# A change to a kernel

A Trainium2 kernel in Tile for eight cores. Each change is traced through the code before it is run; then its result is given, and at the end why.

## The inputs

From the reference program:

~~~python
kernel_name = 'mk_adj_preln_d2_adj_r2_c40eba'
_drawn_inputs = setup_float32
def setup_float32(seed: int=0):
    np.random.seed(seed)
    _w = jnp.asarray
    def _rec_inputs():
        import jax
        import jax.numpy as jnp
        _gk = jax.random.key(0)
        x = -0.0002037 + 1 * jax.random.normal(jax.random.fold_in(_gk, 1), (5000, 128), jnp.float32)
        _a = jax.random.bernoulli(jax.random.fold_in(_gk, 2), 0.0032, (5000, 5000))
        _af = _a.astype(jnp.float32)
        adj = _af
        return (x, adj)
    x, adj = _rec_inputs()
    def _L0_gnn_setup():
        import jax, jax.numpy as jnp
        import numpy as np
        N = 5000
        F = 128
        C = 16
        AL = 0.1
        EPS = 1e-12
        key = jax.random.key(0)
        k1, k2, k3, k4 = jax.random.split(key, 4)
        A = (jax.random.uniform(k1, (N, N)) > 0.99).astype(jnp.float32)
        x = jax.random.normal(k2, (N, F), dtype=jnp.float32)
        h0 = jax.random.normal(k3, (N, F), dtype=jnp.float32)
        labels = jax.random.randint(k4, (N,), 0, C)
        y = jax.nn.one_hot(labels, C, dtype=jnp.float32)
        return {'input': x, 'A': A, 'h0': h0, 'y': y}
    _L0_gnn_all = _L0_gnn_setup()
    _L0_gnn_in = {k: v for k, v in _L0_gnn_all.items() if k in ('h0', 'y')}
    del _L0_gnn_all
    def _L1_gnn_setup():
        import jax, jax.numpy as jnp
        import numpy as np
        N = 4096
        D = 128
        ALPHA = 0.2
        NEG_INF = -9000000000000000.0
        key = jax.random.key(0)
        k1, k2, k3, k4, k5, k6 = jax.random.split(key, 6)
        inputs = jax.random.normal(k1, (N, D), dtype=jnp.float32)
        adj = (jax.random.uniform(k2, (N, N)) < 32.0 / N).astype(jnp.float32)
        adj = jnp.maximum(adj, jnp.eye(N, dtype=jnp.float32))
        cmt_weight = jax.random.uniform(k3, (N, 1), dtype=jnp.float32)
        W = jax.random.normal(k4, (D, D), dtype=jnp.float32) * (1.0 / np.sqrt(D))
        a1 = jax.random.normal(k5, (D, 1), dtype=jnp.float32) * 0.1
        a2 = jax.random.normal(k6, (D, 1), dtype=jnp.float32) * 0.1
        return {'inputs': inputs, 'adj': adj, 'cmt_weight': cmt_weight, 'W': W, 'a1': a1, 'a2': a2}
    _L1_gnn_all = _L1_gnn_setup()
    _L1_gnn_in = {k: v for k, v in _L1_gnn_all.items() if k in ('cmt_weight', 'W', 'a1', 'a2')}
    del _L1_gnn_all
    return {'x': x, 'adj': adj, 'L0_gnn_h0': _L0_gnn_in['h0'], 'L0_gnn_y': _L0_gnn_in['y'], 'L1_gnn_cmt_weight': _L1_gnn_in['cmt_weight'], 'L1_gnn_W': _L1_gnn_in['W'], 'L1_gnn_a1': _L1_gnn_in['a1'], 'L1_gnn_a2': _L1_gnn_in['a2']}
def setup_float32(seed=0):
    import zlib
    import numpy as np
    out = dict(_drawn_inputs(seed))
    spreads = {}
    factors = {'L1_gnn_a1': 3.676}
    for name, (base, spread) in spreads.items():
        noise = np.random.default_rng([zlib.crc32(name.encode()), seed]).standard_normal(out[name].shape)
        drawn = base * np.exp(spread * noise) if base else spread * noise
        out[name] = jnp.asarray(drawn.astype(out[name].dtype))
    for name, factor in factors.items():
        out[name] = (out[name] * factor).astype(out[name].dtype)
    return out
def setup_inputs():
    return {k: jnp.asarray(v).astype(jnp.bfloat16) for k, v in setup_float32(0).items()}
~~~

## The kernel

This version passes the check below.

~~~python
import math
from contextlib import ExitStack
import concourse.bass as bass
from concourse import mybir
from concourse.masks import make_identity
AF = mybir.ActivationFunctionType
ALU = mybir.AluOpType
AX = mybir.AxisListType
BF = mybir.dt.bfloat16
F32 = mybir.dt.float32
U16 = mybir.dt.uint16
ET = mybir.EngineType
N, D, C = 5000, 128, 16
NT, NB, P = 40, 5, 128
NR = 8
OWN = NB * P
LAST = N - OWN
JL = NT - NB
DUP = NT * P - N
PW = 136
HW_ = PW // 2
F0 = 40.0
RMAX = math.exp(0.8 * F0)
FSAFE = 39.0
EPS = 1e-5
TINY = 1e-30
RW = 64
E1 = 3
def input_shard_spec():
    return {}
def kernel(tc, ins, outs):
    nc = tc.nc
    V, S, G, T = nc.vector, nc.scalar, nc.gpsimd, nc.tensor
    x, adj, h0, y = ins["x"], ins["adj"], ins["L0_gnn_h0"], ins["L0_gnn_y"]
    W, a1, a2 = ins["L1_gnn_W"], ins["L1_gnn_a1"], ins["L1_gnn_a2"]
    out = outs[0]
    pid = nc.partition_id()
    base = nc.s_assert_within(pid * OWN - (pid // 7) * DUP, 0, LAST,
                              skip_runtime_bounds_check_because="4480 - 120 is the largest value, at pid 7")
    def rows(t):
        return t[bass.ds(base, OWN), :].rearrange("(b p) f -> p b f", p=P)
    with (
        tc.sbuf_pool(name="cst", bufs=1) as cst,
        tc.sbuf_pool(name="big", bufs=1) as big,
        tc.sbuf_pool(name="sml", bufs=2) as sml,
        tc.tile_pool(name="drm", bufs=1, space=bass.MemoryType.DRAM) as drm,
        ExitStack() as late,
        ExitStack() as early,
    ):
        xs = big.tile([P, NB, D], BF, name="xs")
        hown = cst.tile([P, NB, D], BF, name="hown")
        at = big.tile([P, NB, NT, P], BF, name="at")
        ph1 = early.enter_context(tc.sbuf_pool(name="ph1", bufs=1))
        h = ph1.tile([P, NT, D], BF, name="h")
        yt = cst.tile([P, NT, 32], BF, name="yt")
        wn = cst.tile([P, D], BF, name="wn")
        av = cst.tile([P, 2], BF, name="av")
        h0s = cst.tile([P, NB, D], BF, name="h0s")
        V.memset(yt[:], 0.0)
        mk = big.tile([P, NT, NB, P], BF, name="mk")
        an = mk[:].rearrange("p t b i -> p (t b i)")[:, NT * OWN - N:NT * OWN]
        with tc.manual_schedule(engines={ET.SP}):
            nc.sync.dma_start(out=xs[:], in_=rows(x))
            nc.sync.dma_start(out=yt[:, 0:JL, 0:C], in_=y[0:LAST + DUP, :].rearrange("(t p) c -> p t c", p=P))
            nc.sync.dma_start(out=yt[:, JL:NT, 0:C], in_=y[LAST:N, :].rearrange("(t p) c -> p t c", p=P))
            for lo, hi in ((0, 2048), (2048, N)):
                nc.sync.dma_start(out=an[:, lo:hi], in_=adj[bass.ds(base, P), lo:hi])
        G.dma_start(out=wn[:], in_=W[:, :])
        G.dma_start(out=av[:, 0:1], in_=a2[:, :])
        G.dma_start(out=av[:, 1:2], in_=a1[:, :])
        S.preload_act_table_set("natural_log_exp_and_others")
        def load_at(b):
            for lo, hi, c in ((0, JL, 0), (JL, NT, LAST)):
                nc.sync.dma_start_transpose(out=at[:, b, lo:hi, :], in_=adj[bass.ds(base + b * P, P), c:c + (hi - lo) * P])
        ident = cst.tile([P, P], BF, name="ident")
        tn = cst.tile([P, P], BF, name="tn")
        V.memset(tn[:], TINY * N / P)
        wide = cst.tile([P, 4 * P], BF, name="wide")
        V.memset(wide[:], 1.0)
        onesb = wide[:, 0:P]
        epst = cst.tile([P, 1], F32, name="epst")
        V.memset(epst[:], EPS)
        lnc = cst.tile([P, 2], F32, name="lnc")
        V.memset(lnc[:, 0:1], math.log(0.8))
        V.memset(lnc[:, 1:2], math.log(0.2))
        negone = cst.tile([P, 1], F32, name="negone")
        V.memset(negone[:], -1.0)
        val = cst.tile([P, NT], BF, name="val")
        V.memset(val[:], 1.0)
        V.memset(val[0:DUP, JL:JL + 1], 0.0)
        vdup = cst.tile([P, RW], BF, name="vdup")
        V.memset(vdup[:], 1.0)
        V.memset(vdup[0:DUP, :], 0.0)
        vown = cst.tile([P, NB], F32, name="vown")
        V.tensor_copy(out=vown[:], in_=val[:, bass.ds(pid * NB, NB)])
        y4 = cst.tile([P, 10, P], BF, name="y4")
        own4 = cst.tile([P, NB, P], BF, name="own4")
        wcat = cst.tile([P, D + 2], BF, name="wcat")
        xh = cst.tile([P, NB, D], F32, name="xh")
        x1 = cst.tile([P, NB, D], F32, name="x1")
        x1p = cst.tile([P, NB, D], F32, name="x1p")
        x1d = drm.tile([NB * P, D], F32, name="x1d")
        payf = [cst.tile([P, n, HW_], F32, name=f"payf{k}") for k, n in enumerate((E1, NB - E1))]
        every = [big.tile([P, NR, n, HW_], F32, name=f"every{k}") for k, n in enumerate((E1, NB - E1))]
        for t in payf:
            V.memset(t[:], 0.0)
        rrow = cst.tile([P, NB, P], BF, name="rrow")
        safe = cst.tile([1, 1], mybir.dt.int32, name="safe")
        fin = [cst.tile([P, n, D], BF, name=f"fin{k}") for k, n in enumerate((3, 2))]
        free = at[:].rearrange("p b t i -> p (b t i)")
        gath = [free[:, 0:3072].rearrange("p (r b f) -> p r b f", r=NR, f=D),
                free[:, 3072:5120].rearrange("p (r b f) -> p r b f", r=NR, f=D)]
        gv = free[:, 5120:11520].rearrange("p (k n) -> p k n", n=NB * P)
        xwv = free[:, 11520:19200].rearrange("p (k n) -> p k n", n=NB * P)
        rlv = free[:, 19200:25600].rearrange("p (k n) -> p k n", n=NB * P)
        with tc.psum_pool(name="psA", bufs=1) as psA, tc.psum_pool(name="psS", bufs=1) as psS:
            def y_prep():
                for q0, q1 in ((0, 8), (8, 10)):
                    tp = psA.tile([P, 8, P], BF, name="acc", bufs=3)
                    for q in range(q0, q1):
                        T.transpose(tp[:, q - q0, :], yt[:, 4 * q:4 * q + 4, :].rearrange("p a c -> p (a c)"), ident[:])
                    S.activation(out=y4[:, q0:q1, :], in_=tp[:, 0:q1 - q0, :], func=AF.Copy)
                yown = cst.tile([P, NB, 4, 32], BF, name="yown")
                V.tensor_copy(out=yown[:], in_=yt[:, bass.ds(pid * NB, NB), None, :].to_broadcast([P, NB, 4, 32]))
                tp = psA.tile([P, 8, P], BF, name="acc", bufs=3)
                for b in range(NB):
                    T.transpose(tp[:, b, :], yown[:, b, :, :].rearrange("p a c -> p (a c)"), ident[:])
                S.activation(out=own4[:], in_=tp[:, 0:NB, :], func=AF.Copy)
            def w_prep():
                tp = psA.tile([P, 8, P], BF, name="acc", bufs=3)
                T.transpose(tp[:, 0, :], wn[:], ident[:])
                wt = cst.tile([P, P], BF, name="wt")
                V.tensor_copy(out=wt[:], in_=tp[:, 0, :])
                tpf = psA.tile([P, 2], F32, name="acc", bufs=3)
                T.matmul(tpf[:], lhsT=wt[:], rhs=av[:], start=True, stop=True)
                V.tensor_copy(out=wcat[:, 0:D], in_=wn[:])
                V.tensor_copy(out=wcat[:, D:D + 2], in_=tpf[:])
                T.matmul(tpf[0:1, 0:1], lhsT=wcat[:, D:D + 1], rhs=wcat[:, D:D + 1], start=True, stop=True)
                V.tensor_scalar(out=safe[:], in0=tpf[0:1, 0:1], scalar1=FSAFE * FSAFE / D, scalar2=None, op0=ALU.is_le)
            def a_prep(q):
                tp = psA.tile([P, 8, P], BF, name="acc", bufs=3)
                for k in range(8):
                    j = 8 * q + k
                    c = j * P if j < JL else LAST + (j - JL) * P
                    T.transpose(tp[:, k, :], an[:, c:c + P], ident[:])
                V.tensor_copy(out=at[:, 0, 8 * q:8 * q + 8, :], in_=tp[:])
            def warm(n):
                wm = psA.tile([P, 512], F32, name="acc", bufs=3)
                for _ in range(n):
                    T.matmul(wm[:, 0:P], lhsT=ident[:], rhs=onesb, start=True, stop=True)
            def ln_own():
                st = sml.tile([P, NB, 6], F32, name="st")
                for t in range(NB):
                    V.bn_stats(out=st[:, t, :], in_=xs[:, t, :])
                mv = sml.tile([P, 4, NB], F32, name="mv")
                s, d, m2, _ = (mv[:, k, :] for k in range(4))
                V.tensor_tensor(out=d, in0=st[:, :, 1], in1=st[:, :, 4], op=ALU.subtract)
                V.tensor_tensor(out=m2, in0=st[:, :, 2], in1=st[:, :, 5], op=ALU.add)
                V.tensor_tensor(out=s, in0=st[:, :, 1], in1=st[:, :, 4], op=ALU.add)
                V.tensor_tensor(out=d, in0=d, in1=d, op=ALU.mult)
                V.scalar_tensor_tensor(out=m2, in0=d, scalar=32.0, in1=m2, op0=ALU.mult, op1=ALU.add)
                rs = sml.tile([P, NB], F32, name="rs")
                S.activation(out=rs[:], in_=m2, func=AF.Ln, scale=1.0 / D, bias=epst[:])
                S.activation(out=rs[:], in_=rs[:], func=AF.Exp, scale=-0.5)
                V.tensor_tensor(out=rs[:], in0=rs[:], in1=vown[:], op=ALU.mult)
                nmr = sml.tile([P, NB], F32, name="nmr")
                V.scalar_tensor_tensor(out=nmr[:], in0=s, scalar=-0.5, in1=rs[:], op0=ALU.mult, op1=ALU.mult)
                for t in range(NB):
                    if t < 3:
                        V.tensor_scalar(out=hown[:, t, :], in0=xs[:, t, :], scalar1=rs[:, t:t + 1],
                                        scalar2=nmr[:, t:t + 1], op0=ALU.mult, op1=ALU.add)
                    else:
                        S.activation(out=hown[:, t, :], in_=xs[:, t, :], func=AF.Relu,
                                     scale=rs[:, t:t + 1], bias=nmr[:, t:t + 1])
                V.tensor_scalar(out=hown[:, 0:3, :], in0=hown[:, 0:3, :], scalar1=0.0, scalar2=None, op0=ALU.max)
            LAG = 3
            WARM = 5
            FILL = (8, 8, 8, 4)
            THIRDS = ((0, 3, 6), (3, 6, 18), (6, 10, 32))
            tiles = {}
            rsums = psA.tile([P, 8, RW], F32, name="rsums")
            def scores(b, t, mid=lambda: None):
                q0, q1, _ = THIRDS[t]
                ss = ph1.tile([P, 16, P], BF, name="ss", bufs=LAG + 3)
                ab = ph1.tile([P, 16, P], BF, name="ab", bufs=LAG + 1)
                tiles[b, t] = ss, ab
                sp = [psS.tile([P, 2, 4, P], F32, name=f"sp{k}") for k in range(2)]
                def half(k):
                    for q in range(q0, q1):
                        for g in range(2):
                            o = 64 * k + 32 * g
                            T.matmul(sp[k][:, g, q - q0, :], lhsT=y4[o:o + 32, q, :], rhs=own4[o:o + 32, b, :],
                                     start=True, stop=True, tile_position=(o, 0))
                    S.activation(out=ss[:, 0:4 * (q1 - q0), :].rearrange("p (q g) i -> p g q i", g=4)[:, 2 * k:2 * k + 2, :, :],
                                 in_=sp[k][:, :, 0:q1 - q0, :], func=AF.Copy)
                half(0)
                mid()
                half(1)
            def share(b, t):
                q0, q1, p0 = THIRDS[t]
                return q0, q1, p0 + 4 * (b == NB - 1 and t == 2)
            def mult(b, t):
                q0, q1, p0 = share(b, t)
                ss, ab = tiles[b, t]
                n, k = 4 * (q1 - q0), p0 - 4 * q0
                G.tensor_tensor(out=ss[:, k:n, :], in0=ss[:, k:n, :], in1=at[:, b, p0:4 * q1, :], op=ALU.mult)
                V.tensor_tensor(out=ss[:, 0:k, :], in0=ss[:, 0:k, :], in1=at[:, b, 4 * q0:p0, :], op=ALU.mult)
            def absol(b, t):
                q0, q1, _ = THIRDS[t]
                ss, ab = tiles[b, t]
                n = 4 * (q1 - q0)
                V.tensor_scalar(out=ab[:, 0:n, :].bitcast(U16), in0=ss[:, 0:n, :].bitcast(U16),
                                scalar1=0x7FFF, scalar2=None, op0=ALU.bitwise_and)
            def prod(b, t):
                q0, q1, _ = THIRDS[t]
                ss, ab = tiles[b, t]
                if t == 0:
                    tiles[b] = psA.tile([P, 512], F32, name="acc", bufs=3)
                for j in range(4 * q0, 4 * q1):
                    T.matmul(tiles[b][:, 0:D], lhsT=ss[:, j - 4 * q0, :], rhs=h[:, j, :], start=(j == 0), stop=(j == NT - 1))
            def rowsum(b, t):
                q0, q1, _ = THIRDS[t]
                ss, ab = tiles[b, t]
                for j in range(4 * q0, 4 * q1):
                    T.matmul(rsums[:, b, :], lhsT=ab[:, j - 4 * q0, :], rhs=vdup[:] if j == JL else onesb[:, 0:RW], start=(j == 0), stop=(j == NT - 1))
            def chain(b):
                cb, rsum = tiles[b], rsums[:, b, :]
                acc = cb[:, 0:D]
                wp = cb[:, D:2 * D + 2]
                usum = cb[:, 2 * D + 2:2 * D + 3]
                ztp = cb[:, 264:264 + P // 2].bitcast(BF)
                ri = sml.tile([P, 1], F32, name="ri", bufs=3)
                st = sml.tile([P, 6], F32, name="st2", bufs=3)
                mv = sml.tile([P, 2], F32, name="mv2", bufs=3)
                rs = sml.tile([P, 1], F32, name="rs2", bufs=3)
                rs8 = sml.tile([P, 2], F32, name="rs8", bufs=3)
                ln = sml.tile([P, 1], F32, name="ln", bufs=3)
                rsb = sml.tile([P, 1], BF, name="rsb", bufs=3)
                z = sml.tile([P, D], BF, name="z", bufs=3)
                zt = sml.tile([P, P], BF, name="zt", bufs=3)
                r = sml.tile([P, 1], F32, name="r", bufs=3)
                dd = sml.tile([P, 1], F32, name="dd", bufs=3)
                dg = sml.tile([P, P], BF, name="dg", bufs=NB)
                pk, bb = (0, b) if b < E1 else (1, b - E1)
                pay = payf[pk][:].bitcast(BF)
                pf = payf[pk][:, bb, D // 2 + 1:D // 2 + 4]
                def s0():
                    V.tensor_scalar(out=ri[:], in0=rsum[:, 0:1], scalar1=1e-12, scalar2=1.0 / 0.9, op0=ALU.max, op1=ALU.mult)
                def s1():
                    V.reciprocal(out=ri[:], in_=ri[:])
                def s2():
                    V.scalar_tensor_tensor(out=x1[:, b, :], in0=acc, scalar=ri[:], in1=xh[:, b, :],
                                           op0=ALU.mult, op1=ALU.add)
                    nc.sync.dma_start(out=x1d[b * P:(b + 1) * P, :], in_=x1[:, b, :])
                def s3():
                    V.bn_stats(out=st[:], in_=x1[:, b, :])
                def s4():
                    V.bn_aggr(out=mv[:], in_=st[:])
                def s4a():
                    S.activation(out=ln[:], in_=mv[:, 1:2], func=AF.Ln, bias=epst[:])
                    S.activation(out=rs[:], in_=ln[:], func=AF.Exp, scale=-0.5)
                    S.activation(out=rs8[:, 0:1], in_=ln[:], func=AF.Exp, scale=-0.5, bias=lnc[:, 0:1])
                    S.activation(out=rs8[:, 1:2], in_=ln[:], func=AF.Exp, scale=-0.5, bias=lnc[:, 1:2])
                    if b > 0:
                        S.activation(out=rsb[:], in_=ln[:], func=AF.Exp, scale=-0.5)
                def s5():
                    V.tensor_scalar(out=z[:], in0=x1[:, b, :], scalar1=mv[:, 0:1], scalar2=0.0, op0=ALU.subtract, op1=ALU.max)
                def s5a():
                    if b == 0:
                        V.tensor_tensor(out=rsb[:], in0=rs[:], in1=vown[:, b:b + 1], op=ALU.mult)
                        V.tensor_tensor(out=rs[:], in0=rs[:], in1=vown[:, b:b + 1], op=ALU.mult)
                def s6():
                    T.transpose(ztp, z[:], ident[:])
                def s6a():
                    V.tensor_copy(out=zt[:], in_=ztp)
                def s7():
                    T.matmul(wp, lhsT=zt[:], rhs=wcat[:], start=True, stop=True)
                    T.matmul(usum, lhsT=z[:], rhs=rsb[:], start=True, stop=True)
                def s7r():
                    S.activation(out=r[:], in_=wp[:, D + 1:D + 2], func=AF.Exp, scale=rs8[:, 0:1])
                def s7b():
                    S.activation(out=dd[:], in_=wp[:, D:D + 1], func=AF.Exp, scale=rs8[:, 1:2])
                    S.activation(out=pf[:, 1:2], in_=wp[:, D:D + 1], func=AF.Exp, scale=rs8[:, 0:1])
                    S.activation(out=pf[:, 0:1], in_=wp[:, D:D + 1], func=AF.Copy, scale=rs[:])
                    S.activation(out=pf[:, 2:3], in_=usum, func=AF.Copy)
                    if b > 0:
                        S.activation(out=pay[:, bb, D:D + 1], in_=dd[:], func=AF.Copy)
                def s7a():
                    V.tensor_scalar(out=pay[:, bb, 0:D], in0=wp[:, 0:D], scalar1=rs[:], scalar2=dd[:], op0=ALU.mult, op1=ALU.mult)
                    if b == 0:
                        V.tensor_scalar(out=pay[:, bb, D:D + 1], in0=dd[:], scalar1=vown[:, b:b + 1], scalar2=None, op0=ALU.mult)
                def s8():
                    V.tensor_scalar(out=r[:], in0=r[:], scalar1=RMAX, scalar2=None, op0=ALU.min)
                    V.tensor_scalar(out=dg[:], in0=ident[:], scalar1=r[:], scalar2=None, op0=ALU.mult)
                dgs.append(dg)
                return dict(s0=s0, s1=s1, s2=s2, s3=s3, s4=s4, s4a=s4a, s5=s5, s5a=s5a, s6=s6, s6a=s6a, s7=s7, s7a=s7a,
                            s7r=s7r, s7b=s7b, s8=s8)
            dgs = []
            WHEN = {(1, "v"): ["s0"], (1, "a"): ["s1"], (1, "b"): ["s2"], (1, "c"): ["s3"], (2, "v"): ["s4"], (2, "a"): ["s5"],
                    (3, "m"): ["s4a"], (3, "v"): ["s5a"], (4, "m"): ["s6"], (4, "v"): ["s6a"], (5, "m"): ["s7", "s7r", "s7b"],
                    (5, "v"): ["s8", "s7a"]}
            def run(b, *names):
                for n in names:
                    if n in steps[b]:
                        steps[b].pop(n)()
            def rows_of_r(b0, b1):
                rp = tiles.setdefault("rp", psS.tile([P, 2, 4, P], F32, name="sp1"))[:].rearrange("p g q i -> p (g q) i")
                for b in range(b0, b1):
                    T.matmul(rp[:, b, :], lhsT=onesb, rhs=dgs[b][:], start=True, stop=True)
                S.activation(out=rrow[:, b0:b1, :], in_=rp[:, b0:b1, :], func=AF.Copy)
            steps = {}
            live = {}
            def slot(i, name):
                for b, i0 in live.items():
                    if (i - i0, name) in WHEN:
                        run(b, *WHEN[i - i0, name])
            def mask(b, t):
                lo, hi = 4 * THIRDS[t][0], 4 * THIRDS[t][1]
                V.tensor_scalar(out=mk[:, lo:hi, b, :], in0=at[:, b, lo:hi, :], scalar1=0.0, scalar2=None, op0=ALU.is_gt)
            def gprep(b, eng):
                eng.tensor_tensor(out=gv[:, 0:NR, b * P:(b + 1) * P], in0=mk[:, 4::NB, b, :],
                                  in1=rrow[:, b, None, :].to_broadcast([P, NR, P]), op=ALU.mult)
                eng.tensor_tensor(out=gv[:, NR:NR + 2, b * P:(b + 1) * P], in0=mk[:, 3 * NB + 2::4 * NB, b, :],
                                  in1=rrow[:, b, None, :].to_broadcast([P, 2, P]), op=ALU.mult)
            with tc.manual_schedule(engines={ET.PE, ET.Activation, ET.DVE, ET.Pool, ET.SP}):
                make_identity(nc, ident[:])
                ln_own()
                y_prep()
                w_prep()
                a_prep(0)
                a_prep(1)
                with tc.collective(replica_groups=[list(range(8))], shared_outs=[h[:]], sems=1) as ch:
                    ch.remote_dma_broadcast_einops(h[:].rearrange("p (r b) f -> p r b f", r=NR), hown[:],
                                                   remote_sem=ch.sems[0], repeat="R p b f -> S p R b f")
                    ch.wait_inc(ch.sems[0], 16, acquire=[h[:]])
                load_at(1)
                nc.sync.dma_start(out=h0s[:], in_=rows(h0))
                for b in range(2, NB):
                    load_at(b)
                order = [(b, t) for b in range(NB) for t in range(3)]
                def send(k):
                    cc.remote_dma_broadcast_einops(every[k][:], payf[k][:], remote_sem=cc.sems[k], repeat="R p b f -> S p R b f")
                last = len(order)
                made = summed = 0
                for i in range(last + 1):
                    lag = LAG if i < 10 else 2 if i < last else 1
                    done = []
                    while made < min(i - lag + 1, last):
                        done.append(order[made])
                        made += 1
                    def mid():
                        slot(i, "m")
                        for d in done:
                            prod(*d)
                    if i < last:
                        scores(*order[i], mid=mid)
                        if i < 2:
                            for q in ((2,), (3, 4))[i]:
                                a_prep(q)
                        if i < 4:
                            warm(FILL[i])
                        while summed < i - (2 if i < 12 else 1):
                            rowsum(*order[summed])
                            summed += 1
                    else:
                        mid()
                    if i == 3:
                        V.scalar_tensor_tensor(out=xh[:], in0=h0s[:], scalar=0.1, in1=xs[:], op0=ALU.mult, op1=ALU.add)
                    slot(i, "p")
                    slot(i, "v")
                    slot(i, "e")
                    if 1 <= i < last + 1:
                        absol(*order[i - 1])
                    if i == last:
                        while summed < last:
                            rowsum(*order[summed])
                            summed += 1
                    slot(i, "a")
                    if i < last:
                        mult(*order[i])
                    slot(i, "b")
                    if 1 <= i < last + 1 and order[i - 1][0] < 4:
                        mask(*order[i - 1])
                    slot(i, "c")
                    for b, t in done:
                        if t == 2:
                            live[b], steps[b] = i, chain(b)
                    slot(i, "q")
                    if i == last - 2:
                        cc = late.enter_context(tc.collective(
                            replica_groups=[list(range(8))], shared_outs=[t[:] for t in every] + gath, sems=4))
                run(2, "s6", "s6a", "s7", "s7r", "s7b", "s8", "s7a")
                send(0)
                run(3, "s4", "s5", "s4a", "s6")
                run(4, "s0", "s1", "s2", "s3")
                run(3, "s6a")
                rows_of_r(0, 3)
                gprep(0, G)
                run(4, "s4", "s5", "s4a")
                run(3, "s7", "s7r", "s7b")
                warm(WARM)
                mask(4, 0)
                run(4, "s6", "s6a")
                run(3, "s8", "s7a")
                warm(WARM)
                run(4, "s7", "s7r", "s7b")
                warm(WARM)
                mask(4, 1)
                run(4, "s8", "s7a")
                rows_of_r(3, 5)
                send(1)
                gprep(1, G)
                gprep(2, G)
                warm(WARM)
                mask(4, 2)
            nc.sync.dma_start(out=x1p[:], in_=x1d[:].rearrange("(p b) f -> p b f", b=NB))
        with tc.psum_pool(name="ps2", bufs=1, reuse_waits="tile") as ps2:
            for k in range(2):
                cc.wait_inc(cc.sems[k], 16, acquire=[every[k][:]])
            accs = ps2.tile([P, NB, 512], F32, name="accs")
            started = set()
            rr = rrow[:].rearrange("p b i -> p (b i)")
            ut = cst.tile([P, 2], F32, name="ut")
            utb = cst.tile([P, P], BF, name="utb")
            def gather_rows(w, k, r, t, bs=range(NB), stop=False):
                for b in bs:
                    T.matmul(accs[:, b, 0:D + 1], lhsT=w[:, b::NB], rhs=every[k][:].bitcast(BF)[:, r, t, 0:D + 1],
                             start=(b not in started), stop=stop)
                    started.add(b)
            def weights(w, k, r, t):
                V.tensor_scalar(out=w, in0=rr, scalar1=every[k][:, r, t, D // 2 + 2:D // 2 + 3], scalar2=1.0,
                                op0=ALU.mult, op1=ALU.max)
            def edges(k, r, t):
                return mk[:, r * NB + k * E1 + t, :, :].rearrange("p b i -> p (b i)")
            def share_out():
                own, pool, act = [], [], []
                for k, n in enumerate((E1, NB - E1)):
                    for r in range(NR):
                        for t in range(n):
                            if k * E1 + t == 4 or (k * E1 + t == 2 and r in (3, 7)):
                                act.append((k, r, t))
                            elif k * E1 + t == 1 or (k and r in (1, 4, 6)):
                                pool.append((k, r, t))
                            else:
                                own.append((k, r, t))
                ev = []
                td, tp, ta = 0, 5000, 5200
                for x in act:
                    ta = max(ta, 4500 * x[0]) + 813
                    ev.append((ta - 813, "act", x))
                    ev.append((ta + 200, "pe", x))
                n, wait = 0, None
                def mask_last(td):
                    if wait is None:
                        return td
                    ev.append((td, "tt", wait))
                    ev.append((td + 402 + 150, "pe", wait))
                    return td + 402
                while own or pool:
                    n += 1
                    if pool and (not own or tp < td + 1500):
                        x, mine = pool.pop(0), False
                    else:
                        x, mine = own.pop(0), True
                    ev.append((td, "ts", x))
                    td = mask_last(td + 296)
                    wait = x if mine else None
                    if not mine:
                        tp = max(tp, td + 150)
                        ev.append((tp, "pool", x))
                        tp += 1349
                        ev.append((tp + 150, "pe", x))
                    if n == 5:
                        ev.append((td, "g", None))
                        td += 1608
                    if n == 22:
                        ev.append((td, "u", None))
                        td += 500
                mask_last(td)
                ev.sort(key=lambda z: z[0])
                return ev
            with tc.manual_schedule(engines={ET.PE, ET.Activation, ET.DVE, ET.Pool}):
                ev = share_out()
                left = sum(e[1] == "pe" for e in ev)
                held, ends = {}, []
                nx = nr = 0
                for _, what, x in ev:
                    if what == "ts":
                        held[x] = xwv[:, nx % 12, :]
                        nx += 1
                        weights(held[x], *x)
                    elif what in ("tt", "pool"):
                        (V if what == "tt" else G).tensor_tensor(out=held[x], in0=held[x], in1=edges(*x), op=ALU.mult)
                    elif what == "act":
                        k, r, t = x
                        held[x] = rlv[:, nr, :]
                        nr += 1
                        S.activation(out=held[x], in_=gv[:, r if k else NR + r // 4, :], func=AF.Relu,
                                     scale=every[k][:, r, t, D // 2 + 2:D // 2 + 3], bias=negone[:])
                    elif what == "g":
                        gprep(3, V)
                        gprep(4, V)
                    elif what == "u":
                        for k in range(2):
                            V.tensor_reduce(out=ut[:, k:k + 1], in_=every[k][:, :, :, D // 2 + 3], axis=AX.XY, op=ALU.add)
                        V.tensor_tensor(out=ut[:, 0:1], in0=ut[:, 0:1], in1=ut[:, 1:2], op=ALU.add)
                        V.tensor_scalar(out=utb[:], in0=onesb, scalar1=ut[:, 0:1], scalar2=TINY, op0=ALU.mult, op1=ALU.mult)
                    else:
                        left -= 1
                        if left == 8:
                            for b in range(NB):
                                T.matmul(accs[:, b, 0:D], lhsT=utb[:], rhs=wn[:], start=False, stop=False)
                                T.matmul(accs[:, b, D:D + 1], lhsT=tn[:], rhs=onesb[:, 0:1], start=False, stop=False)
                        ws = [held[x]] if x in held else []
                        if any(e[1] == "act" and e[2] == x for e in ev):
                            ws.append(edges(*x))
                        if left < 3:
                            ends += [(w, x) for w in ws]
                        else:
                            for w in ws:
                                gather_rows(w, *x)
                for bs in (range(0, 3), range(3, NB)):
                    for w, x in ends:
                        gather_rows(w, *x, bs=bs, stop=w is ends[-1][0])
            rd = cst.tile([P, NB], F32, name="rd")
            for k, (b0, b1) in enumerate(((0, 3), (3, 5))):
                V.reciprocal(out=rd[:, b0:b1], in_=accs[:, b0:b1, D])
                for b in range(b0, b1):
                    nu = sml.tile([P, D], F32, name="nu", bufs=3)
                    if b - b0 == 1:
                        V.tensor_scalar(out=nu[:], in0=accs[:, b, 0:D], scalar1=rd[:, b:b + 1], scalar2=0.0, op0=ALU.mult, op1=ALU.max)
                    else:
                        S.activation(out=nu[:], in_=accs[:, b, 0:D], func=AF.Relu, scale=rd[:, b:b + 1])
                    V.tensor_tensor(out=fin[k][:, b - b0, :], in0=nu[:], in1=x1p[:, b, :], op=ALU.add)
                cc.remote_dma_broadcast_einops(gath[k], fin[k][:], remote_sem=cc.sems[2 + k], repeat="R p b f -> S p R b f")
            for k, (b0, b1) in enumerate(((0, 3), (3, 5))):
                cc.wait_inc(cc.sems[2 + k], 16, acquire=[gath[k]])
                nb = b1 - b0
                eng = (nc.sync, nc.scalar)[k]
                eng.dma_start(out=out[0:7 * 640, :].rearrange("(r p b) f -> p r b f", r=7, b=NB)[:, :, b0:b1, :],
                              in_=gath[k][:, 0:7, :, :])
                eng.dma_start(out=out[LAST + DUP:N, :].rearrange("(p b) f -> p b f", b=NB)[:, b0:b1, :],
                              in_=gath[k][DUP // NB:P, 7, :, :])
        late.close()
        early.close()
        ok = nc.values_load(safe[0:1, 0:1], min_val=0, max_val=1)
        with tc.If(ok == 0):
            guarded(tc, nc, base, adj, out, x1, wcat, ident, epst, free, mk[:].rearrange("p t b i -> p (t b i)"))
def guarded(tc, nc, base, adj, out, x1, wcat, ident, epst, m1, m2):
    V, S, G, T = nc.vector, nc.scalar, nc.gpsimd, nc.tensor
    with (
        tc.sbuf_pool(name="gs", bufs=1) as gs,
        tc.sbuf_pool(name="gt", bufs=2) as gt,
        tc.psum_pool(name="gp", bufs=1) as gp,
    ):
        own = gs.tile([P, NB, HW_], F32, name="own")
        alls = gs.tile([P, NR, NB, HW_], F32, name="alls")
        res = gs.tile([P, NB, D], BF, name="res")
        allr = m1[:, 20160:25280].rearrange("p (r b f) -> p r b f", r=NR, f=D)
        f1 = gs.tile([P, NB], F32, name="f1")
        idf = gs.tile([P, P], F32, name="idf")
        V.tensor_copy(out=idf[:], in_=ident[:])
        onesf = gs.tile([P, P], F32, name="onesf")
        V.memset(onesf[:], 1.0)
        V.memset(own[:], 0.0)
        for b in range(NB):
            st = gt.tile([P, 6], F32, name="gst")
            V.bn_stats(out=st[:], in_=x1[:, b, :])
            mv = gt.tile([P, 2], F32, name="gmv")
            V.bn_aggr(out=mv[:], in_=st[:])
            rs = gt.tile([P, 1], F32, name="grs")
            S.activation(out=rs[:], in_=mv[:, 1:2], func=AF.Ln, bias=epst[:])
            S.activation(out=rs[:], in_=rs[:], func=AF.Exp, scale=-0.5)
            z = gt.tile([P, D], F32, name="gz")
            V.tensor_scalar(out=z[:], in0=x1[:, b, :], scalar1=mv[:, 0:1], scalar2=rs[:], op0=ALU.subtract, op1=ALU.mult)
            zb = gt.tile([P, D], BF, name="gzb")
            V.tensor_scalar(out=zb[:], in0=z[:], scalar1=0.0, scalar2=None, op0=ALU.max)
            tp = gp.tile([P, P], BF, name="gtp")
            T.transpose(tp[:], zb[:], ident[:])
            zt = gt.tile([P, P], BF, name="gzt")
            V.tensor_copy(out=zt[:], in_=tp[:])
            wp = gp.tile([P, D + 2], F32, name="gwp")
            T.matmul(wp[:], lhsT=zt[:], rhs=wcat[:], start=True, stop=True)
            V.tensor_copy(out=own[:].bitcast(BF)[:, b, 0:D], in_=wp[:, 0:D])
            V.tensor_copy(out=own[:, b, D // 2 + 1:D // 2 + 2], in_=wp[:, D:D + 1])
            V.tensor_copy(out=f1[:, b:b + 1], in_=wp[:, D + 1:D + 2])
        inc = nc.gpsimd.remote_dma_broadcast_local_sem_inc
        with tc.collective(replica_groups=[list(range(8))], shared_outs=[alls[:], allr], sems=4) as c:
            c.remote_dma_broadcast_einops(alls[:], own[:], remote_sem=c.sems[0], local_sem=c.sems[1],
                                          repeat="R p b f -> S p R b f")
            c.wait_inc(c.sems[1], inc, acquire_for_writing=[own[:]], block_collective=True)
            c.wait_inc(c.sems[0], 16, acquire=[alls[:]])
            f2 = m1[:, 5120:5120 + 2 * N].bitcast(F32)
            for jt in range(NT):
                dg = gt.tile([P, P], F32, name="gdg")
                V.tensor_scalar(out=dg[:], in0=idf[:], scalar1=alls[:, jt // NB, jt % NB, D // 2 + 1:D // 2 + 2],
                                scalar2=None, op0=ALU.mult)
                fp = gp.tile([P, P], F32, name="gfp")
                T.matmul(fp[:], lhsT=onesf[:], rhs=dg[:], start=True, stop=True)
                lo = jt * P if jt < JL else LAST + (jt - JL) * P
                S.activation(out=f2[:, lo:lo + P], in_=fp[:], func=AF.Copy)
            e = m2[:, 0:2 * N].bitcast(F32)
            am = m2[:, 2 * N:4 * N].bitcast(F32)
            an = m1[:, 15120:15120 + N]
            wf = m2[:, 4 * N:4 * N + NT * P]
            w = wf.rearrange("p (t i) -> p t i", i=P)
            V.memset(w, 0.0)
            for b in range(NB):
                nc.sync.dma_start(out=an, in_=adj[bass.ds(base + b * P, P), :])
                V.tensor_scalar(out=e, in0=f2, scalar1=f1[:, b:b + 1], scalar2=None, op0=ALU.add)
                V.scalar_tensor_tensor(out=e, in0=e, scalar=0.2, in1=e, op0=ALU.mult, op1=ALU.max)
                V.tensor_scalar(out=am, in0=an, scalar1=0.0, scalar2=None, op0=ALU.is_gt)
                V.tensor_tensor(out=e, in0=e, in1=am, op=ALU.mult)
                V.tensor_scalar(out=am, in0=am, scalar1=1.0, scalar2=9e15, op0=ALU.subtract, op1=ALU.mult)
                V.tensor_tensor(out=e, in0=e, in1=am, op=ALU.add)
                m = gt.tile([P, 1], F32, name="gm")
                V.tensor_reduce(out=m[:], in_=e, axis=AX.X, op=ALU.max)
                V.tensor_scalar(out=m[:], in0=m[:], scalar1=-1.0, scalar2=None, op0=ALU.mult)
                sums = gt.tile([P, 2], F32, name="gsum")
                S.activation(out=wf[:, 0:JL * P], in_=e[:, 0:JL * P], func=AF.Exp, bias=m[:],
                             accum_out=sums[:, 0:1])
                S.activation(out=wf[:, JL * P + DUP:NT * P], in_=e[:, JL * P:N], func=AF.Exp, bias=m[:],
                             accum_out=sums[:, 1:2])
                V.tensor_tensor(out=sums[:, 0:1], in0=sums[:, 0:1], in1=sums[:, 1:2], op=ALU.add)
                V.reciprocal(out=sums[:, 0:1], in_=sums[:, 0:1])
                acc = gp.tile([P, D], F32, name="gacc")
                for q in range(0, NT, 8):
                    tp = gp.tile([P, 8, P], BF, name="gtp8")
                    for k in range(8):
                        T.transpose(tp[:, k, :], w[:, q + k, :], ident[:])
                    wt = gt.tile([P, 8, P], BF, name="gwt")
                    V.tensor_copy(out=wt[:], in_=tp[:])
                    for k in range(8):
                        jt = q + k
                        T.matmul(acc[:], lhsT=wt[:, k, :], rhs=alls[:].bitcast(BF)[:, jt // NB, jt % NB, 0:D],
                                 start=(jt == 0), stop=(jt == NT - 1))
                nu = gt.tile([P, D], F32, name="gnu")
                S.activation(out=nu[:], in_=acc[:], func=AF.Relu, scale=sums[:, 0:1])
                V.tensor_tensor(out=res[:, b, :], in0=nu[:], in1=x1[:, b, :], op=ALU.add)
            c.remote_dma_broadcast_einops(allr, res[:], remote_sem=c.sems[2], local_sem=c.sems[3],
                                          repeat="R p b f -> S p R b f")
            c.wait_inc(c.sems[3], inc, acquire_for_writing=[res[:]], block_collective=True)
            c.wait_inc(c.sems[2], 16, acquire=[allr])
        nc.sync.dma_start(out=out[0:7 * 640, :].rearrange("(r b p) f -> p r b f", r=7, b=NB), in_=allr[:, 0:7, :, :])
        nc.sync.dma_start(out=out[LAST + P:N, :].rearrange("(b p) f -> p b f", p=P), in_=allr[:, 7, 1:NB, :])
        nc.sync.dma_start(out=out[LAST + DUP:LAST + P, :], in_=allr[DUP:P, 7, 0, :])
~~~

## The check

Each version is built for the chip and then run in the instruction-level simulator with its race detector on. The run must end, and the outputs must be finite and agree with the reference within bounds. A version can fail by a data race, a semaphore race, a deadlock, NaN or inf, wrong values, a read of memory that it has not written, or a refusal by the build. The simulator fills memory that was never written with NaN and refuses most reads of bytes that still belong to an earlier tile. Tile gives a tile its slot at its first write; tiles of one tag take their slots in the order in which the code first writes them, while other ready work may be reordered; a deadlock over slots is found when the kernel is built. The race detector takes semaphore waits and drains, with what follows from them, as order. Queue order serves between TensorE's matmuls and transposes, except in the row-tile case below; on another engine it does not order a compute instruction's write after an earlier compute instruction's read, whatever the distance. It also counts as data races, when nothing orders them, two engines on one PSUM bank and 32-partition quadrant, reads included; two matmuls from different row tiles of one tiling mode into one bank and quadrant; and two Pool instructions in which different Q7 cores both read or both write the same 16 partitions, the cores being counted from each operand's start partition. A wait on an engine's compute instruction covers its earlier compute instructions. Most reads of SBUF or PSUM bytes last written under another tensor's name are refused, padding included.

## Change 1, to the kernel above

~~~diff
--- before.py
+++ after.py
@@ -395,24 +395,25 @@
                 run(4, "s0", "s1", "s2", "s3")
                 run(3, "s6a")
                 rows_of_r(0, 3)
+                warm(8)
                 gprep(0, G)
                 run(4, "s4", "s5", "s4a")
                 run(3, "s7", "s7r", "s7b")
-                warm(WARM)
+                warm(4)
                 mask(4, 0)
                 run(4, "s6", "s6a")
                 run(3, "s8", "s7a")
-                warm(WARM)
+                warm(4)
                 run(4, "s7", "s7r", "s7b")
-                warm(WARM)
-                mask(4, 1)
+                rows_of_r(3, 4)
+                warm(8)
+                gprep(3, V)
                 run(4, "s8", "s7a")
-                rows_of_r(3, 5)
+                rows_of_r(4, 5)
                 send(1)
                 gprep(1, G)
                 gprep(2, G)
-                warm(WARM)
-                mask(4, 2)
+                warm(14)
             nc.sync.dma_start(out=x1p[:], in_=x1d[:].rearrange("(p b) f -> p b f", b=NB))
         with tc.psum_pool(name="ps2", bufs=1, reuse_waits="tile") as ps2:
             for k in range(2):
@@ -445,7 +446,8 @@
                                 own.append((k, r, t))
                 ev = []
                 td, tp, ta = 0, 5000, 5200
-                for x in act:
+                for m, x in enumerate(act):
+                    ev.append((350 * m if not x[0] else 4500 + 350 * m, "pem", x))
                     ta = max(ta, 4500 * x[0]) + 813
                     ev.append((ta - 813, "act", x))
                     ev.append((ta + 200, "pe", x))
@@ -470,9 +472,9 @@
                         ev.append((tp, "pool", x))
                         tp += 1349
                         ev.append((tp + 150, "pe", x))
-                    if n == 5:
-                        ev.append((td, "g", None))
-                        td += 1608
+                    if n in (2, 5, 8):
+                        ev.append((td, {2: "m1", 5: "m2", 8: "g"}[n], None))
+                        td += 800 if n == 8 else 500
                     if n == 22:
                         ev.append((td, "u", None))
                         td += 500
@@ -497,9 +499,12 @@
                         nr += 1
                         S.activation(out=held[x], in_=gv[:, r if k else NR + r // 4, :], func=AF.Relu,
                                      scale=every[k][:, r, t, D // 2 + 2:D // 2 + 3], bias=negone[:])
+                    elif what == "pem":
+                        gather_rows(edges(*x), *x)
                     elif what == "g":
-                        gprep(3, V)
                         gprep(4, V)
+                    elif what in ("m1", "m2"):
+                        mask(4, int(what[1]))
                     elif what == "u":
                         for k in range(2):
                             V.tensor_reduce(out=ut[:, k:k + 1], in_=every[k][:, :, :, D // 2 + 3], axis=AX.XY, op=ALU.add)
@@ -511,14 +516,10 @@
                             for b in range(NB):
                                 T.matmul(accs[:, b, 0:D], lhsT=utb[:], rhs=wn[:], start=False, stop=False)
                                 T.matmul(accs[:, b, D:D + 1], lhsT=tn[:], rhs=onesb[:, 0:1], start=False, stop=False)
-                        ws = [held[x]] if x in held else []
-                        if any(e[1] == "act" and e[2] == x for e in ev):
-                            ws.append(edges(*x))
                         if left < 3:
-                            ends += [(w, x) for w in ws]
+                            ends.append((held[x], x))
                         else:
-                            for w in ws:
-                                gather_rows(w, *x)
+                            gather_rows(held[x], *x)
                 for bs in (range(0, 3), range(3, NB)):
                     for w, x in ends:
                         gather_rows(w, *x, bs=bs, stop=w is ends[-1][0])
~~~

### Trace

**Step 1. The hunks.**
- Tail of phase 1: `warm` counts change (psA tag `acc`). `rows_of_r(3, 5)` splits into (3, 4) and (4, 5), on `rp`, tag `sp1`. `gprep(3, V)` moves up, reading `mk` and `rrow` and writing `gv`. `mask(4, 1)` and `mask(4, 2)` leave.
- `share_out`, act loop: each act item gets a new `"pem"` event.
- `share_out`, main loop: `"g"` moves from n = 5 to n = 8. `"m1"` and `"m2"` appear at n = 2 and 5.
- Dispatcher: `"pem"` runs `gather_rows(edges(*x), *x)`. `"g"` keeps only `gprep(4, V)`. `"m1"`/`"m2"` run `mask(4, 1)` and `mask(4, 2)`.
- `"pe"` branch: the edge term leaves; only `held[x]` is gathered.

**Step 2. `warm` in the tail.** `wm` is F32 [P, 512], one bank of `acc` with bufs=3, and its matmuls write only columns 0:P, all with `start=True`. Nothing reads it. Could the extra `warm(8)` before `gprep(0, G)` take a bank of a live chain? The live `acc` tiles there are `tiles[3]` and `tiles[4]`, both still used by later chain steps. The third slot rotates to the warm tiles, and the number of `warm` calls in the tail goes from four to five. Before: after rows 3,4 the order of calls is warm tile by warm tile, read here as three slots in a ring. The first warm takes the slot of `tiles[2]`, whose last reads come in the loop's last pass; the next in ring order takes the slot of `tiles[3]`, and so on.

Does the wait for that slot close a cycle? This needs the order on the PE queue. In the new code the calls are: warm(8), then chain 3 `s7`, warm(4), chain 4 `s6`, warm(4), chain 4 `s7`, warm(8), warm(14).
- If released slots are taken from a free pool, as Tile's scheduler does, each warm tile is released after its own matmuls, so one free slot serves every warm.
- Under a strict ring, the second warm (after 3's `s7`) would wait for the last reads of `tiles[3]`: ACT `s7b`, already issued, and DVE `s7a`, issued after `mask(4, 0)` and 4's `s6a`. `s6a` needs 4's `s6` on PE, behind that warm. In the old code a warm at that same place was the first of the ring; here it is the second.

Slots are allocated from a free pool, so the ring reading is not what the code rests on. Before the first warm `tiles[2]` is finished with, so one slot becomes free and stays available to each warm in turn. No cycle follows.

**Step 3. `rows_of_r` split.** `rp` viewed as [P, 8, P] F32 puts b = 0..3 in one bank and b = 4 in the next. For (3, 4): is `dgs[3]` filled? `run(3, "s8", "s7a")` precedes it and `s8` writes `dg`. The write at `rp[:, 3, :]` shares a bank with the ACT read of b = 0..2, a pair Tile orders by bank. `start=True` clears bits only; rows 0..2 are already copied. For (4, 5): `run(4, "s8", "s7a")` comes just before. The `setdefault` argument builds a fresh tile object that is never written, so it takes no slot. These hold.

**Step 4. `gprep(3, V)`.** It reads `mk[:, 4::NB, 3, :]`, `mk[:, 17::20, 3, :]` and `rrow[:, 3, :]`. Block 3's masks were all run in the loop (`order[i - 1][0] < 4`), and `rrow` was just written by `rows_of_r(3, 4)`. The destination `gv[..., 384:512]` lies in `free` 5120..11520, that is, in `at` blocks 1 and 2, whose readers are done. DVE may write all of these bf16 SBUF operands. Closed.

**Step 5. Who writes block 4 of `mk` now?** `mask(b, t)` writes `mk[:, lo:hi, b, :]`, where THIRDS gives tiles 0..11, 12..23 and 24..39. The loop masks only b < 4. The tail keeps `mask(4, 0)`: tiles 0..11. So on entry to phase 2, `mk[:, 12:40, 4, :]` has no mask. The only other writer of `mk` before phase 2 is `an`, flat elements 20600..25599, which begins inside tile 32.

**Step 6. When do `m1` and `m2` come?** By hand with td = 0, tp = 5000:
- n = 1: `tp < td + 1500` is false, so own; `ts` at 0, td = 296, `wait` set.
- n = 2: own again; `ts` at 296, td = 592; `tt` at 592, td = 994. Then `("m1")` at 994, td = 1494.
- n = 3: `ts` at 1494, `tt` at 1790, td = 2192. n = 4: td = 2890. n = 5: 2890 + 1500 = 4390 < 5000, still own; td = 3588, so `m2` at 3588, td = 4088.
- n = 6: 5588 > 5000, so a pool item; n = 8 gives `g` after both masks.

So `gprep(4, V)`, which reads tiles 4..39 of block 4, follows `m2`. The early own items are tiles 0, 2, 5, 7, 10; their `tt` reads need only `mask(4, 0)`. The first pool item, tile 1, is also covered.

**Step 7. When do the `pem` events come?** `act` is collected in order k, r, t. For k = 0 the condition `k * E1 + t == 2 and r in (3, 7)` gives (0, 3, 2) and (0, 7, 2). For k = 1, t = 1 gives r = 0..7. With `350 * m if not x[0] else 4500 + 350 * m`: m = 0 at 0, m = 1 at 350, m = 2 at 5200, up to m = 9 at 7650.

The k = 1 items (tiles 4, 9, ..., 39) follow `m2` at 3588. The first two do not: times 0 and 350 precede `m1` at 994. `ev.sort(key=lambda z: z[0])` leaves `pem` (0, 3, 2) at the very front, and the dispatcher issues in that order.

**Step 8. What does the first `pem` read?** `edges(0, 3, 2)` is `mk[:, 3*5 + 0 + 2, :, :]` = tile 17, flattened to 640 columns b·128 + i. `gather_rows` takes `w[:, b::NB]`, every fifth column, so for each b it includes about 26 columns from 512..639, the block-4 part. For b = 0: 515, 520, ..., 635.

In flat `mk` that is 17·640 + 512 = 11392 up to 11519. It is below 20600, so `an` never wrote it; tile 17 is outside `mask(4, 0)`'s 0..11. `mask(4, 1)`, which would write it, is issued later at 994. Tile orders by program order, so the mask becomes a write after the read and must even wait for it. No engine timing can supply the value first.

`mk` is one `big` tile with its own slot and no earlier tenant, so these bytes have never been written and hold the NaN fill. They enter as the stationary operand of a matmul into `accs`, from which the output is formed.

**Step 9. The second `pem`.** (0, 7, 2) is tile 37; block 4 sits at 24192..24319, inside `an`. It reads raw `adj` values of another row under `mk`'s name: finite but wrong. Step 8 comes first.

**Step 10. Remaining places.** ACT's `rlv` writes from 5200 on reuse `at` block 4 only after `m2` read it. Each `pe` event of an act item has `held[x]` set by its `act` event 200 earlier, since `ta - 813` precedes `ta + 200`. The first matmul into each `accs` bank is now the `pem` one, with `start` true through `started`. These are sound.

**Step 11. Weighing.** The read in step 8 is certain on every schedule, at the first matmuls of phase 2, and earlier than the wrong values of step 9. The forecast is a read of `mk[:, 17, 4, :]` before anything wrote it; if that surfaces only through the fill, it would appear as NaN in `accs`. The root is the unwritten read.

Verdict before the run: it reads memory that it has not written, or goes out of bounds (chance of passing: 3 in 100).

### Result

The version read memory that it had not written, or went out of bounds.

~~~text
concourse.bass_interp.WorkerFailure: Worker process crashed during simulation: 1 (exit code 1), 2 (exit code 1), 3 (exit code 1), 4 (exit code 1), 5 (exit code 1), 6 (exit code 1), 7 (exit code 1), 8 (exit code 1)
Worker 1 raised RuntimeError: Attempt to read data for sbuf tensor mk_124 (id: 14) accessed memory that's partially uninitialized
(The other workers' errors are in this exception's `raised`, and on stderr.)
~~~

## Trying a fix

Step 8 found it: the message's partially uninitialized `mk_124` is `mk`, tile 17, block 4, gathered at 0 before `m1` at 994. Step 9's tile 37 needs `m2` at 3588. The same slip elsewhere: `act` at 5200 reads `gv` before `g` at 5780 fills block 4.

~~~diff
--- before.py
+++ after.py
@@ -446,7 +446,7 @@
                                 own.append((k, r, t))
                 ev = []
-                td, tp, ta = 0, 5000, 5200
+                td, tp, ta = 0, 5000, 6000
                 for m, x in enumerate(act):
-                    ev.append((350 * m if not x[0] else 4500 + 350 * m, "pem", x))
+                    ev.append((1500 + 2600 * m if not x[0] else 4500 + 350 * m, "pem", x))
                     ta = max(ta, 4500 * x[0]) + 813
                     ev.append((ta - 813, "act", x))
~~~

The two k = 0 gathers come at 1500 and 4100, after `m1` and `m2`; the first `act` comes at 6000, after `g`. `td` and `tp` are untouched, so the ring of 12 in `xwv` keeps its order, and `started` still marks each bank's first matmul. Act gathers end well before the last two `pe` events. The remaining risk is a race or value fault in the moved tail that the first crash hid. Chance of passing: 88 in 100.

The patched version passed the check.

The run confirms the patch as a whole; it was not run on a chip. It cures the fault by program order: tile 17 is gathered after `m1`, tile 37 after `m2`. The two early gathers lose their start at 0 and 350, and all ten `"act"` events move 800 later. No run tested the `ta` edit alone. By the code the first `"act"` event has to follow `"g"`, and `"g"` at n = 7, time 5082, would do that as well, since it precedes 5200.

## Why change 1 failed

The rule is that bytes must be written before they are read. The message names only `mk`; the tile, the block and the reader come from the code. Before the change both masks stood in phase 1, ahead of any `edges` read in phase 2.

By the code a chip would be harmed (not run): leftover SBUF bytes would enter `accs` as matmul weights.

The trace in hindsight. The forecast was right; steps 7 and 8 decided it. Step 10 has two false details that change nothing. It says `held[x]` is set "200 earlier", but from `ta - 813` to `ta + 200` is 1013. It says the `rlv` writes "reuse `at` block 4", but `rlv` starts at 19200 and block 4 at 20480, so its first two slots of 640 lie in block 3.

Step 10 also misses a fault in the code: the `"act"` event of (0, 3, 2) at 5200 reads columns 512..639 of `gv[:, 8, :]` before `gprep(4, V)` writes them, and gets old `at` values, so its closing "These are sound" is false. No printed run shows it, since the first one stopped at `mk`; the patched version moves that event behind `"g"`. The slot reasoning in step 2 leaned on a reading of the allocator; the patched version keeps those `warm` calls and built.

To carry over. When a producer is moved later, or a reader is added or moved earlier, find the place of both in the order of issue (in a sorted event list, their event times). Check for every reader, old or new, that all the bytes it reads have been written by then.
